# Rework of how the pair logits are scaled by the z layer-norm reciprocal deviation: per-batch evacuation, bulk scaling, and the final batches' statistics

A Trainium2 kernel in raw Bass, reviewed for correctness before it was run.

## The reference

~~~python
import numpy as np
import jax
import jax.numpy as jnp
def _softmax(x, axis=-1):
    return jax.nn.softmax(x, axis=axis)
def _gelu(x):
    return jax.nn.gelu(x, approximate=True)
def _silu(x):
    return jax.nn.silu(x)
def _sigmoid(x):
    return jax.nn.sigmoid(x)
def _layernorm(x, axis=-1, eps=1e-5):
    m = jnp.mean(x, axis=axis, keepdims=True)
    v = jnp.var(x, axis=axis, keepdims=True)
    return (x - m) / jnp.sqrt(v + eps)
def _scatter_add(tgt, idx, src, axis=0):
    return tgt.at[idx].add(src)
def _segment_sum(src, seg, n):
    return jax.ops.segment_sum(src, seg, n)
kernel_name = 'mk_conv_preact_d1_conv_nhwc64_5c4015'
def setup_inputs(seed: int = 0):
    np.random.seed(seed)
    _w = jnp.asarray
    def _rec_inputs():
        import jax
        import jax.numpy as jnp
        _gk = jax.random.key(seed)
        x = -0.0004039 + 1 * jax.random.normal(jax.random.fold_in(_gk, 1), (1, 512, 384, 64), jnp.float32)
        return x
    x = _rec_inputs()
    def _L0_conv_setup():
        import jax, jax.numpy as jnp
        import numpy as np
        INF = 1000000000.0
        EPS = 1e-05
        def layer_norm(x, g, b):
            mu = jnp.mean(x, axis=-1, keepdims=True)
            var = jnp.mean(jnp.square(x - mu), axis=-1, keepdims=True)
            return (x - mu) * jax.lax.rsqrt(var + EPS) * g + b
        key = jax.random.key(seed)
        ks = jax.random.split(key, 12)
        B, S, N = (1, 512, 384)
        c_in, c_hid, c_z, H = (64, 32, 128, 8)
        d = c_hid * H
        sc = lambda fan: 1.0 / np.sqrt(fan)
        return {'m': jax.random.normal(ks[0], (B, S, N, c_in), jnp.float32), 'z': jax.random.normal(ks[1], (B, N, N, c_z), jnp.float32), 'mask': jnp.ones((B, N, N), jnp.float32), 'gamma_m': jnp.ones((c_in,), jnp.float32), 'beta_m': jnp.zeros((c_in,), jnp.float32), 'gamma_z': jnp.ones((c_z,), jnp.float32), 'beta_z': jnp.zeros((c_z,), jnp.float32), 'w_z': jax.random.normal(ks[2], (c_z, H), jnp.float32) * sc(c_z), 'b_z': jnp.zeros((H,), jnp.float32), 'w_v': jax.random.normal(ks[3], (c_in, d), jnp.float32) * sc(c_in), 'b_v': jnp.zeros((d,), jnp.float32), 'w_g': jax.random.normal(ks[4], (c_in, d), jnp.float32) * sc(c_in), 'b_g': jnp.zeros((d,), jnp.float32), 'w_o': jax.random.normal(ks[5], (d, c_in), jnp.float32) * sc(d), 'b_o': jnp.zeros((c_in,), jnp.float32)}
    _L0_conv_all = _L0_conv_setup()
    _L0_conv_in = {k: v for k, v in _L0_conv_all.items() if k in ('z', 'mask', 'gamma_m', 'beta_m', 'gamma_z', 'beta_z', 'w_z', 'b_z', 'w_v', 'b_v', 'w_g', 'b_g', 'w_o', 'b_o', )}
    del _L0_conv_all
    return {
        "x": x,
        "L0_conv_z": _L0_conv_in["z"],
        "L0_conv_mask": _L0_conv_in["mask"],
        "L0_conv_gamma_m": _L0_conv_in["gamma_m"],
        "L0_conv_beta_m": _L0_conv_in["beta_m"],
        "L0_conv_gamma_z": _L0_conv_in["gamma_z"],
        "L0_conv_beta_z": _L0_conv_in["beta_z"],
        "L0_conv_w_z": _L0_conv_in["w_z"],
        "L0_conv_b_z": _L0_conv_in["b_z"],
        "L0_conv_w_v": _L0_conv_in["w_v"],
        "L0_conv_b_v": _L0_conv_in["b_v"],
        "L0_conv_w_g": _L0_conv_in["w_g"],
        "L0_conv_b_g": _L0_conv_in["b_g"],
        "L0_conv_w_o": _L0_conv_in["w_o"],
        "L0_conv_b_o": _L0_conv_in["b_o"],
    }
def reference(x, L0_conv_z, L0_conv_mask, L0_conv_gamma_m, L0_conv_beta_m, L0_conv_gamma_z, L0_conv_beta_z, L0_conv_w_z, L0_conv_b_z, L0_conv_w_v, L0_conv_b_v, L0_conv_w_g, L0_conv_b_g, L0_conv_w_o, L0_conv_b_o):
    import jax
    import jax.numpy as jnp
    def _L0_conv_ref(m, z, mask, gamma_m, beta_m, gamma_z, beta_z, w_z, b_z, w_v, b_v, w_g, b_g, w_o, b_o):
        import jax, jax.numpy as jnp
        import numpy as np
        INF = 1000000000.0
        EPS = 1e-05
        def layer_norm(x, g, b):
            mu = jnp.mean(x, axis=-1, keepdims=True)
            var = jnp.mean(jnp.square(x - mu), axis=-1, keepdims=True)
            return (x - mu) * jax.lax.rsqrt(var + EPS) * g + b
        B, S, N, c_in = m.shape
        H = w_z.shape[-1]
        C = w_v.shape[-1] // H
        zn = layer_norm(z, gamma_z, beta_z)
        logits = jnp.einsum('bqkz,zh->bhqk', zn, w_z) + b_z[None, :, None, None]
        logits = logits + (INF * (mask - 1.0))[:, None, :, :]
        w = jax.nn.softmax(logits, axis=-1)
        mn = layer_norm(m, gamma_m, beta_m)
        v = (mn @ w_v + b_v).reshape(B, S, N, H, C)
        o = jnp.einsum('bhqk,bskhc->bsqhc', w, v)
        g = jax.nn.sigmoid(mn @ w_g + b_g).reshape(B, S, N, H, C)
        out = (o * g).reshape(B, S, N, H * C) @ w_o + b_o
        return out
    def _gn(v, G=32, eps=1e-5):
        B_, H_, W_, C_ = v.shape
        g = v.reshape(B_, H_, W_, G, C_ // G)
        m = jnp.mean(g, axis=(1, 2, 4), keepdims=True)
        s = jnp.var(g, axis=(1, 2, 4), keepdims=True)
        return ((g - m) / jnp.sqrt(s + eps)).reshape(v.shape)
    def _ln_c(v, eps=1e-6):
        m = jnp.mean(v, axis=-1, keepdims=True)
        s = jnp.var(v, axis=-1, keepdims=True)
        return (v - m) / jnp.sqrt(s + eps)
    def _ln_t(v, eps=1e-5):
        m = jnp.mean(v, axis=-1, keepdims=True)
        s = jnp.var(v, axis=-1, keepdims=True)
        return (v - m) / jnp.sqrt(s + eps)
    def _to_tokens(v):
        B_, H_, W_, C_ = v.shape
        return v.reshape(B_, H_ * W_, C_)
    def _from_tokens(t, like):
        return t.reshape(like.shape)
    x = x + _L0_conv_ref(_gn(x), L0_conv_z, L0_conv_mask, L0_conv_gamma_m, L0_conv_beta_m, L0_conv_gamma_z, L0_conv_beta_z, L0_conv_w_z, L0_conv_b_z, L0_conv_w_v, L0_conv_b_v, L0_conv_w_g, L0_conv_b_g, L0_conv_w_o, L0_conv_b_o)
    return x
_drawn_inputs = setup_inputs
def setup_inputs(seed=0):
    import zlib
    import numpy as np
    out = dict(_drawn_inputs(seed))
    spreads = {'L0_conv_gamma_m': (1.0, 0.6),
     'L0_conv_beta_m': (0.0, 0.1),
     'L0_conv_gamma_z': (1.0, 0.6),
     'L0_conv_beta_z': (0.0, 2.0),
     'L0_conv_b_z': (0.0, 2.0),
     'L0_conv_b_v': (0.0, 0.1),
     'L0_conv_b_g': (0.0, 2.0),
     'L0_conv_b_o': (0.0, 0.1)}
    factors = {}
    for name, (base, spread) in spreads.items():
        noise = np.random.default_rng([zlib.crc32(name.encode()), seed]).standard_normal(out[name].shape)
        drawn = base * np.exp(spread * noise) if base else spread * noise
        out[name] = jnp.asarray(drawn.astype(out[name].dtype))
    for name, factor in factors.items():
        out[name] = (out[name] * factor).astype(out[name].dtype)
    return out
~~~

## The kernel before

This version passed the check below.

Parts that the change does not touch are left out, as marked.

~~~python
from contextlib import ExitStack
import concourse.bass as bass
from concourse import mybir
F32 = mybir.dt.float32
F16 = mybir.dt.float16
I32 = mybir.dt.int32
ALU = mybir.AluOpType
ACT = mybir.ActivationFunctionType
AX_X = mybir.AxisListType.X
ABSMAX = bass.bass_isa.ReduceOp.absmax
P = 128
EPS = 1e-5
INF = 1e9
W_SCALE = 2.0 ** 14
W_TARGET = 2.0 ** 7
R = 8
PAIRS = 12
PERIOD = 2 * PAIRS
FIRST = 24
AHEAD = 12
AFTER = 10
def pair_weighted(nc, x, z, mask, gamma_m, beta_m, gamma_z, beta_z, w_z, b_z, w_v, b_v, w_g, b_g, w_o, b_o, out):
    _, S, N, C = x.shape
    CZ = z.shape[-1]
    H = w_z.shape[-1]
    D = w_v.shape[-1]
    HC = D // H
    T = N // P
    NG = S // R
    STEPS = NG * PAIRS
    LOOPS = (STEPS - 41 - FIRST) // PERIOD
    TAIL = FIRST + LOOPS * PERIOD
    assert (T, C, CZ, H, D) == (3, 64, 128, 8, 256)
    ZB = 16
    ITER = 6
    QT_LOOPS = N // (ZB * ITER)
    NB = T * QT_LOOPS * ITER
    XB = 128
    NX = S * N // P // XB
    GRP = 32
    assert NX == T * QT_LOOPS
    BEFORE_X = 4
# ... lines 43 to 47 left out
    with ExitStack() as ctx:
        def sb(name, shape, dt):
            return ctx.enter_context(nc.sbuf_tensor(name, shape, dt))
        def sem(name):
            return ctx.enter_context(nc.semaphore(name))
# ... lines 53 to 92 left out
        wz_g = reg_w[:, 3848:3856]
        z_buf = [reg[:, i * ZB * CZ:(i + 1) * ZB * CZ].rearrange("p (k c) -> p k c", c=CZ)
                 for reg in (reg_x, reg_z) for i in range(3)]
        lraw = sb("lraw", [P, 512], F32)
# ... lines 97 to 116 left out
        eps_c = sb("eps_c", [P, 1], F32)
        eps_z = sb("eps_z", [P, ZB], F32)
        gn_mean = sb("gn_mean", [P, C], F32)
        gn_rstd = sb("gn_rstd", [P, C], F32)
# ... lines 121 to 128 left out
        bank = [ctx.enter_context(nc.psum_tensor(f"bank{i}", [P, 512], F32)) for i in range(8)]
        ps_o = bank[0:2]
        ps_v, ps_g, ps_p = bank[2:4], bank[5], bank[6:8]
        ps_lg, ps_back, ps_w = bank[4], bank[5], bank[6:8]
        par_load = sem("par_load")
        mask_load = sem("mask_load")
# ... lines 135 to 138 left out
        out_store = [sem(f"out_store{i}") for i in range(2)]
        consts = sem("consts")
        dlink = sem("dlink")
        prep_w = sem("prep_w")
        wprod = sem("wprod")
        wmax_ready = sem("wmax_ready")
        wmaxa_ready = sem("wmaxa_ready")
        w_ready = sem("w_ready")
        zt_pe = sem("zt_pe")
        zt_sb = sem("zt_sb")
        lg_pe = sem("lg_pe")
        lg_sb = sem("lg_sb")
        bk_pe = sem("bk_pe")
        bk_sb = sem("bk_sb")
        zst_done = sem("zst_done")
        xst_done = sem("xst_done")
        zvar_ready = sem("zvar_ready")
        zrs_ready = sem("zrs_ready")
        mask_ready = sem("mask_ready")
        soft_in = sem("soft_in")
        esum_inv = sem("esum_inv")
        soft_exp = sem("soft_exp")
        soft_w = sem("soft_w")
        wt_pe = sem("wt_pe")
        wh_sb = sem("wh_sb")
        wl_sb = sem("wl_sb")
        gn_part = sem("gn_part")
        gn_mm = sem("gn_mm")
        gn_var = sem("gn_var")
        gn_std = sem("gn_std")
        gn_ready = sem("gn_ready")
        ln_shifted = sem("ln_shifted")
        ln_scaled = sem("ln_scaled")
        ln_summed = sem("ln_summed")
        ln_mean_ok = sem("ln_mean_ok")
        ln_centred = sem("ln_centred")
        ln_squared = sem("ln_squared")
# ... lines 176 to 198 left out
        loop_start = [0]
        def passes(eng, t, body):
            ends = t == T - 1
            body(0, True, False)
            loop_start[0] = 1
            with eng.Fori(1, QT_LOOPS - ends) as i:
                body(i, False, False)
            loop_start[0] = 0
            if ends:
                body(QT_LOOPS - 1, False, True)
        def steps(eng, step):
            for c in range(-AHEAD, FIRST):
                step(0, c)
            with eng.Fori(0, LOOPS) as it:
                for c in range(FIRST, FIRST + PERIOD):
                    step(it, c)
            for c in range(FIRST, FIRST + STEPS + AFTER - TAIL):
                step(LOOPS, c)
        def exists(it, c, shift):
            return not isinstance(it, int) or 0 <= PERIOD * it + c + shift < STEPS
        def ln_group(c, ahead, ahead_1):
            if c == -ahead_1:
                return 1
            return (c + ahead) // PAIRS + 1 if c + ahead >= PAIRS and (c + ahead) % PAIRS == 0 else None
        def wait(eng, s, it, per, n):
            if isinstance(it, int):
                if per * it + n > 0:
                    eng.wait_ge(s, per * it + n)
            else:
                assert per * loop_start[0] + n > 0
                eng.wait_ge(s, it * per + n)
        def divide_sum(eng, t, half):
            hs = slice(4 * half, 4 * half + 4)
            return eng.tensor_tensor(lg[:, t, hs, :], lg[:, t, hs, :],
                                     einv[:, hs].unsqueeze(2).broadcast_to([P, 4, N]), op=ALU.mult)
        @block.sync
        def _(sp):
            sp.dma_start(wvg[:, 0:D], w_v).then_inc(par_load, 16)
            sp.dma_start(wvg[:, D:2 * D], w_g).then_inc(par_load, 16)
            sp.dma_start(bvg[:, 0:D], b_v.rearrange("(a n) -> a n", a=1)).then_inc(par_load, 16)
            sp.dma_start(bvg[:, D:2 * D], b_g.rearrange("(a n) -> a n", a=1)).then_inc(par_load, 16)
            sp.dma_start(wo[:, :, :], w_o.rearrange("(a p) n -> p a n", a=2)).then_inc(par_load, 16)
            sp.dma_start(wz[:, :], w_z).then_inc(par_load, 16)
            sp.dma_start(vec[:, 0:1], gamma_z.rearrange("(p a) -> p a", a=1)).then_inc(par_load, 16)
            sp.dma_start(vec[:, 1:2], beta_z.rearrange("(p a) -> p a", a=1)).then_inc(par_load, 16)
            sp.dma_start(vec[0:C, 2:3], gamma_m.rearrange("(p a) -> p a", a=1)).then_inc(par_load, 16)
            sp.dma_start(vec[0:C, 3:4], beta_m.rearrange("(p a) -> p a", a=1)).then_inc(par_load, 16)
            sp.dma_start(brow[:, 0:H], b_z.rearrange("(a n) -> a n", a=1)).then_inc(par_load, 16)
            sp.dma_start(brow[:, H:H + C], b_o.rearrange("(a n) -> a n", a=1)).then_inc(par_load, 16)
            def at(n, size):
                return n * size if isinstance(n, int) else sp.snap(n * size)
            def load_z(k, slot):
                sp.dma_start(z_buf[slot], z_flat[:, bass.ds(k, ZB), :]).then_inc(z_load[slot], 16)
            def load_chunk(f):
                sp.dma_start(xch.rearrange("p n g e -> p (n g e)"), x_flat[:, bass.ds(f, XB * C)])\
                  .then_inc(xc_load, 16)
            def feed(i):
                for b in range(ITER):
                    if b == BEFORE_X:
                        f, taken = at(i + 1, XB * C), at(i + 1, 1)
                        sp.wait_ge(xst_done, taken)
                        load_chunk(f)
                    k = at((i + 1) * ITER + b, ZB)
                    turned, measured = at(i * ITER + (b + 1), 4), at(i * ITER + (b + 1), 1)
                    sp.wait_ge(zt_pe, turned)
                    sp.wait_ge(zst_done, measured)
                    load_z(k, b)
            for n in range(ITER):
                if n == BEFORE_X:
                    load_chunk(0)
                load_z(n * ZB, n)
            with sp.Fori(0, T * QT_LOOPS - 1) as i:
                feed(i)
            def load_x(row, slot):
                sp.dma_start(xa[:, slot, :, :].rearrange("p (s t) c -> p s (t c)", t=T),
                             x_rows[:, bass.ds(row, R), :]).then_inc(xa_load[slot], 16)
            def load_res(row, slot):
                sp.dma_start(ob[:, slot, :, :, :].rearrange("p s t c -> p s (t c)"),
                             x_rows[:, bass.ds(row, R), :]).then_inc(res_load[slot], 16)
            sp.wait_ge(zt_pe, 4 * (NB - 3))
            sp.wait_ge(zst_done, NB - 3)
            load_x(0, 0)
            load_x(R, 1)
# ... lines 282 to 297 left out
            def step(it, c):
# ... lines 299 to 306 left out
                if c % 12 == 8 and exists(it, c, 16):
# ... lines 308 to 312 left out
                    if exists(it, c, 16 + PERIOD):
                        load_x(count(it, 2 * R, (m + 2) * R), m % 2)
                if c % 12 == 9 and exists(it, c, -21):
                    n = (c - 21) // PAIRS
                    row, ended = count(it, 2 * R, n * R), count(it, 2 * T, T * (n + 1))
                    sp.wait_ge(fin_sb, ended)
                    sp.dma_start(out_rows[:, bass.ds(row, R), :],
                                 ob[:, n % 2, :, :, :].rearrange("p s t c -> p s (t c)"))\
                      .then_inc(out_store[n % 2], 16)
                if c % 12 == 11 and exists(it, c, 1) and exists(it, c, -23):
                    n = (c - 23) // PAIRS
                    row, stored = count(it, 2 * R, (n + 2) * R), count(it, 16, 16 * (n // 2 + 1))
# ... lines 325 to 330 left out
        def _(pool):
# ... lines 332 to 349 left out
            pool.memset(wzc[:, :], 0.0).then_inc(consts, 1)
            pool.memset(eps_c[:, :], EPS).then_inc(consts, 1)
            pool.memset(eps_z[:, :], CZ * EPS).then_inc(consts, 1)
            pool.memset(mhalf[:, :], -0.5).then_inc(consts, 1)
            pool.wait_ge(wmax_ready, 1)
            pool.partition_all_reduce(wmaxa[:, :], wmax[:, :], P, ABSMAX).then_inc(wmaxa_ready, 1)
            mean_b = gn_mean[:, :].unsqueeze(1).broadcast_to([P, R * T, C])
            rstd_b = gn_rstd[:, :].unsqueeze(1).broadcast_to([P, R * T, C])
            bo_b = bzo[:, H:H + C].unsqueeze(1).broadcast_to([P, R * T, C])
            lnm_b = ln_mean[:, :].unsqueeze(2).broadcast_to([P, R * T, C])
            lnr_b = ln_rstd[:, :].unsqueeze(2).broadcast_to([P, R * T, C])
            def shift(it, e):
                a = xa[:, e, :, :]
                wait(pool, xa_load[e], it, 16, 16)
                pool.tensor_tensor(a, a, mean_b, op=ALU.subtract).then_inc(ln_shifted, 1)
            def z_rstd(i, t, b):
                n = t * QT_LOOPS * ITER + b
                wait(pool, zst_done, i, ITER, n + 1)
                wait(pool, zrs_ready, i, ITER, n - 1)
                keys = bass.ds(i * (ITER * ZB) + b * ZB, ZB)
                pool.tensor_tensor(zvar[:, b % 2, :], zst[:, keys, 2], eps_z[:, :], op=ALU.add).then_inc(zvar_ready, 1)
                wait(pool, zvar_ready, i, ITER, n + 1)
                if t:
                    wait(pool, bk_sb, i, ITER, n - QT_LOOPS * ITER + 1)
                pool.tensor_tensor(zrs[:, keys], zvar[:, b % 2, :],
                                   mhalf[:, 0:ZB], op=ALU.pow).then_inc(zrs_ready, 1)
            pool.dma_start(mk[:, :], mask_rows[:, 0, :]).then_inc(mask_load, 16)
            for t in range(T):
                def scale(i, first, last, t=t):
                    for b in range(ITER):
                        if last and b == BEFORE_X:
                            pool.wait_ge(zt_pe, 4 * (NB - 3))
                            pool.wait_ge(zst_done, NB - 3)
                            for e in range(2):
                                pool.memset(xs[:, e, :, :, C - 1:C], 1.0).then_inc(xs_const, 1)
                                pool.memset(xs[:, e, :, :, 2 * C - 1:2 * C], 0.0).then_inc(xs_const, 1)
                            pool.wait_ge(gn_ready, 2)
                            shift(0, 0)
                        z_rstd(i, t, b)
                        if first and t and b in (2, 3):
                            half = b - 2
                            pool.wait_ge(esum_inv, 2 * (t - 1) + half + 1)
                            divide_sum(pool, t - 1, half).then_inc(soft_w, 1)
                            if half == 0:
                                pool.wait_ge(soft_in, 2 * t)
                                pool.dma_start(mk[:, :], mask_rows[:, t, :]).then_inc(mask_load, 16)
                passes(pool, t, scale)
            def normalise(it, e):
                a = xa[:, e, :, :]
                wait(pool, ln_shifted, it, 2, e + 1)
                pool.tensor_tensor(a, a, rstd_b, op=ALU.mult).then_inc(ln_scaled, 1)
                wait(pool, ln_mean_ok, it, 2, e + 1)
                pool.tensor_tensor(a, a, lnm_b, op=ALU.subtract).then_inc(ln_centred, 1)
                wait(pool, ln_var_ok, it, 2, e + 1)
                pool.tensor_tensor(ln_rstd[:, :], ln_var[:, :], mhalf[:, :], op=ALU.pow).then_inc(ln_rstd_ok, 1)
                wait(pool, ln_rstd_ok, it, 2, e + 1)
                pool.tensor_tensor(a, a, lnr_b, op=ALU.mult).then_inc(ln_normed, 1)
                wait(pool, xhi_done, it, 2, e + 1)
                lo = xs[:, e, :, :, C:2 * C - 1].rearrange("p t s c -> p s t c")
# ... lines 409 to 411 left out
            def residual(it, e):
                r = ob[:, e, :, :, :].rearrange("p s t c -> p (s t) c")
                wait(pool, res_load[e], it, 16, 16)
                pool.tensor_tensor(r, r, bo_b, op=ALU.add).then_inc(res_ready, 1)
            normalise(0, 0)
            shift(0, 1)
# ... lines 418 to 428 left out
        def _(act):
            def exponentials(t, half):
                act.wait_ge(soft_in, 2 * t + half + 1)
                for h in range(4 * half, 4 * half + 4):
                    act.activation(lg[:, t, h, :], lg[:, t, h, :], ACT.Exp, bias=nmax[:, h:h + 1],
                                   accum_out=esum[:, h:h + 1]).then_inc(soft_exp, 1)
            def weights_hi(t, half):
                for k in range(T):
                    w = (2 * t + half) * T + k
                    act.wait_ge(wt_pe, w + 1)
                    act.activation(wth[:, k, 4 * half:4 * half + 4, t * P:(t + 1) * P],
                                   ps_w[w % 2][:, :].rearrange("p (h q) -> p h q", h=4), ACT.Copy)\
                       .then_inc(wh_sb, 1)
            for t in range(T):
                def turn(i, first, last, t=t):
                    for b in range(ITER + 1):
                        n = t * QT_LOOPS * ITER + b
                        if b < ITER:
                            wait(act, lg_pe, i, ITER, n - 1)
# ... lines 448 to 450 left out
                        if b:
                            wait(act, lg_pe, i, ITER, n)
                            wait(act, bk_pe, i, ITER, n - 1)
                            act.activation(lraw[:, :], ps_lg[:, :], ACT.Copy).then_inc(lg_sb, 1)
                        if first and t:
                            if b in (2, 3):
                                exponentials(t - 1, b - 2)
                            if b == 6:
                                weights_hi(t - 1, 0)
                                weights_hi(t - 1, 1)
                        if last and b == 6:
                            act.wait_ge(gn_var, 1)
                            act.activation(gn[:, 5, :], gn[:, 4, :], ACT.Sqrt).then_inc(gn_std, 1)
                passes(act, t, turn)
            def square(m):
                act.activation(sq, xa[:, m % 2, :, :], ACT.Square).then_inc(ln_squared, 1)
            def store_hi(m):
                act.activation(xs[:, m % 2, :, :, 0:C - 1].rearrange("p t s c -> p s t c"),
                               xa[:, m % 2, :, 0:C - 1].rearrange("p (s t) c -> p s t c", t=T), ACT.Copy)\
                   .then_inc(xhi_done, 1)
            exponentials(T - 1, 0)
            act.wait_ge(ln_centred, 1)
            square(0)
            exponentials(T - 1, 1)
            weights_hi(T - 1, 0)
            act.wait_ge(ln_normed, 1)
            store_hi(0)
            weights_hi(T - 1, 1)
            def step(it, c):
                two = lambda off: (off % PERIOD) // PAIRS
                if exists(it, c, 12):
                    q = c + 12
                    t, sp_ = q % PAIRS // 4, q % 4
                    wait(act, v_pe, it, PERIOD, q + 1)
                    if q % PAIRS == 0:
                        wait(act, o_pe, it, PERIOD, q - PAIRS)
                    act.activation(vh[:, two(q), t, :, 2 * sp_:2 * sp_ + 2, :].rearrange("p h s c -> p s h c"),
                                   ps_v[q % 2][:, :].rearrange("p (s h c) -> p s h c", s=2, h=H), ACT.Copy)\
                       .then_inc(vh_sb, 1)
# ... lines 490 to 504 left out
                m = ln_group(c, 10, 6)
                if m and exists(it, c, 22):
                    wait(act, ln_centred, it, 2, m + 1)
                    square(m)
                m = ln_group(c, 6, 1)
                if m and exists(it, c, 18):
                    wait(act, ln_normed, it, 2, m + 1)
                    for t in range(T):
# ... lines 513 to 516 left out
        def _(dve):
            links = [0]
            def link(ins):
                ins.then_inc(dlink, 1)
                links[0] += 1
# ... lines 522 to 526 left out
            dve.tensor_copy(beta_sel[:, 2 * C - 1:2 * C], vec[0:C, 3:4])
            dve.tensor_scalar(wvg_g[:, :], wvg[:, :], vec[0:C, 2:3], None, ALU.mult)
            dve.tensor_scalar(wz_g[:, :], wz[:, :], vec[:, 0:1], None, ALU.mult)
            dve.tensor_scalar(beta_zb[:, :], mean_m[:, :], float(P), vec[:, 1:2], ALU.mult, ALU.mult)\
               .then_inc(prep_w, 1)
            dve.wait_ge(wprod, 1)
            dve.tensor_scalar(wzc[:, 0:H], bank[7][:, 0:H], float(CZ) ** 0.5, None, ALU.mult)
            dve.tensor_copy(bzo[:, :], bank[7][:, H:2 * H + C])
            link(dve.tensor_copy(wfull[:, :], bank[6][:, :]))
            for i in range(2):
                dve.tensor_reduce(wmax[:, i:i + 1], wfull[:, i * D:(i + 1) * D], axis=AX_X, op=ALU.max,
# ... lines 538 to 540 left out
            dve.wait_ge(wmaxa_ready, 1)
            link(dve.tensor_scalar(wmaxa[:, :], wmaxa[:, :], 1e-30, None, ALU.max))
            link(dve.tensor_scalar(wpow[:, :].bitcast(I32), wmaxa[:, :].bitcast(I32), 0x7F800000, None,
                                   ALU.bitwise_and))
            link(dve.reciprocal(wscale[:, :], wpow[:, :]))
            dve.tensor_scalar(wback[:, :], wpow[:, :], 1.0 / W_TARGET, None, ALU.mult)
            link(dve.tensor_scalar(wscale[:, :], wscale[:, :], W_TARGET, None, ALU.mult))
            dve.tensor_tensor(oscale[:, :], wback[:, 0:1], wback[:, 2:3], op=ALU.mult)
            for i in range(2):
                dve.tensor_scalar(wvg_hi[:, i * D:(i + 1) * D], wfull[:, i * D:(i + 1) * D], wscale[:, i:i + 1],
                                  None, ALU.mult)
            link(dve.tensor_scalar(wo_hi[:, :, :], wo[:, :, :], wscale[:, 2:3], None, ALU.mult))
            for i in range(2):
                dve.scalar_tensor_tensor(wvg_lo[:, i * D:(i + 1) * D], wfull[:, i * D:(i + 1) * D],
                                         wscale[:, i:i + 1], wvg_hi[:, i * D:(i + 1) * D], ALU.mult, ALU.subtract)
            dve.scalar_tensor_tensor(wo_lo[:, :, :], wo[:, :, :], wscale[:, 2:3], wo_hi[:, :, :],
                                     ALU.mult, ALU.subtract).then_inc(w_ready, 1)
            def group_norm():
                cnt = 2 * NX
                dve.wait_ge(xst_done, NX)
                dve.wait_ge(zt_pe, 4 * (NB - 2))
                dve.wait_ge(zst_done, NB - 2)
                link(dve.tensor_reduce(gn[:, 0, :], xst3[:, :, :, 1], axis=AX_X, op=ALU.add))
                link(dve.tensor_scalar(gn[:, 0, :], gn[:, 0, :], 1.0 / cnt, None, ALU.mult))
                dve.tensor_copy(gn[:, 1, :], gn[:, 0, :]).then_inc(gn_part, 1)
                link(dve.tensor_tensor(tmp, xst3[:, :, :, 1], gn[:, 0, :].unsqueeze(2).broadcast_to([P, GRP, cnt]),
                                       op=ALU.subtract))
                link(dve.tensor_tensor(tmp, tmp, tmp, op=ALU.mult))
                link(dve.tensor_reduce(gn[:, 2, :], tmp, axis=AX_X, op=ALU.add))
                link(dve.tensor_reduce(gn[:, 3, :], xst3[:, :, :, 2], axis=AX_X, op=ALU.add))
                link(dve.scalar_tensor_tensor(gn[:, 2, :], gn[:, 2, :], float(XB), gn[:, 3, :], ALU.mult, ALU.add))
                dve.wait_ge(gn_mm, 1)
                for e in range(2):
                    dve.tensor_copy(gn_mean[:, :].rearrange("p (g e) -> p g e", e=2)[:, :, e], ps_w[1][:, 0:GRP])
                link(dve.tensor_tensor(gn[:, 3, :], gn[:, 0, :], ps_w[1][:, 0:GRP], op=ALU.subtract))
                link(dve.tensor_tensor(gn[:, 3, :], gn[:, 3, :], gn[:, 3, :], op=ALU.mult))
                dve.scalar_tensor_tensor(gn[:, 2, :], gn[:, 2, :], 1.0 / (cnt * XB), gn[:, 3, :],
                                         ALU.mult, ALU.add).then_inc(gn_part, 1)
                dve.wait_ge(gn_mm, 2)
                dve.tensor_scalar(gn[:, 4, :], ps_w[1][:, GRP:2 * GRP], EPS, None, ALU.add).then_inc(gn_var, 1)
                dve.wait_ge(gn_std, 1)
                link(dve.reciprocal(gn[:, 3, :], gn[:, 5, :]))
                for e in range(2):
                    dve.tensor_copy(gn_rstd[:, :].rearrange("p (g e) -> p g e", e=2)[:, :, e], gn[:, 3, :])\
                       .then_inc(gn_ready, 1)
            LO_AT = (16, 18, 21, 24, 27, 30)
            def mask_term(t):
                dve.wait_ge(mask_load, 16 * (t + 1))
                dve.tensor_scalar(mk[:, :], mk[:, :], -1.0, INF, ALU.add, ALU.mult).then_inc(mask_ready, 1)
            def biased(t, half):
                hs = slice(4 * half, 4 * half + 4)
                dve.wait_ge(bk_sb, (t + 1) * QT_LOOPS * ITER)
                dve.wait_ge(mask_ready, t + 1)
                for h in range(4 * half, 4 * half + 4):
                    last = dve.scalar_tensor_tensor(lg[:, t, h, :], lg[:, t, h, :], bzo[:, h:h + 1], mk[:, :],
                                                    ALU.add, ALU.add)
                link(last)
                dve.tensor_reduce(nmax[:, hs], lg[:, t, hs, :], axis=AX_X, op=ALU.max, negate=True)\
                   .then_inc(soft_in, 1)
            def normalised(t, half):
                hs = slice(4 * half, 4 * half + 4)
                dve.wait_ge(soft_exp, H * t + 4 * half + 4)
                if t:
                    dve.wait_ge(soft_w, 2 * t)
                link(dve.reciprocal(einv[:, hs], esum[:, hs]))
                last = dve.tensor_scalar(einv[:, hs], einv[:, hs], W_SCALE, None, ALU.mult)
                last.then_inc(esum_inv, 1)
                if t == T - 1:
                    dve.wait_ge(esum_inv, 2 * t + half + 1)
                    divide_sum(dve, t, half).then_inc(soft_w, 1)
            def weights_lo(w):
                t, half, k = w // (2 * T), w // T % 2, w % T
                dve.wait_ge(wh_sb, w + 1)
                at = (slice(None), k, slice(4 * half, 4 * half + 4), slice(t * P, (t + 1) * P))
                dve.tensor_tensor(wtl[at], ps_w[w % 2][:, :].rearrange("p (h q) -> p h q", h=4), wth[at],
                                  op=ALU.subtract).then_inc(wl_sb, 1)
            for t in range(T):
                def measure(i, first, last, t=t):
                    def z_stats(b):
                        n = t * QT_LOOPS * ITER + b
                        wait(dve, z_load[b], i, 16, 16 * (n // ITER + 1))
                        for k in range(0, ZB, 2):
                            ins = dve.bn_stats(zst[:, bass.ds(i * (ITER * ZB) + (b * ZB + k), 2), :]
                                               .rearrange("p k s -> p (k s)"),
                                               z_buf[b][:, k:k + 2, :].rearrange("p k c -> p c k"))
                        ins.then_inc(zst_done, 1)
                    def keep_logits(b):
                        n = t * QT_LOOPS * ITER + b
                        wait(dve, bk_pe, i, ITER, n + 1)
                        wait(dve, zrs_ready, i, ITER, n + 1)
                        keys = bass.ds(i * (ITER * ZB) + b * ZB, ZB)
                        dve.tensor_tensor(
                            lg[:, t, :, keys].rearrange("p h (j k) -> p h j k", k=4),
                            ps_back[:, :].rearrange("p (k j h) -> p h j k", k=4, j=4)[:, 0:H, :, :],
                            zrs[:, keys].rearrange("p (j k) -> p j k", k=4).unsqueeze(1)
                            .broadcast_to([P, H, 4, 4]), op=ALU.mult).then_inc(bk_sb, 1)
                    weave = first and t
                    for b in range(BEFORE_X):
                        if weave and b == 0:
                            mask_term(t - 1)
                        z_stats(b)
                        if b >= 2:
                            keep_logits(b - 2)
                        if weave:
                            (biased if b < 2 else normalised)(t - 1, b % 2)
                    m = t * QT_LOOPS
                    wait(dve, xc_load, i, 16, 16 * (m + 1))
                    for g in range(GRP):
                        ins = dve.bn_stats(xst[:, g, bass.ds(i + m, 1), :].rearrange("p x s -> p (x s)"),
                                           xch[:, :, g, :])
                        if g in (4, 10):
                            keep_logits(2 + g // 10)
                        if weave and g in LO_AT:
                            weights_lo((t - 1) * 2 * T + LO_AT.index(g))
                    ins.then_inc(xst_done, 1)
                    if last:
                        group_norm()
                    for b in range(BEFORE_X, ITER):
                        z_stats(b)
                        if b == ITER - 1:
                            keep_logits(b - 1)
                    keep_logits(ITER - 1)
                passes(dve, t, measure)
            def mean_of(m):
                dve.tensor_reduce(ln_sum[:, :], xa[:, m % 2, :, :], axis=AX_X, op=ALU.add).then_inc(ln_summed, 1)
            def variance_of(m):
                dve.tensor_reduce(ln_ssq[:, :], sq, axis=AX_X, op=ALU.add).then_inc(ln_ssummed, 1)
            def mean_out():
                dve.tensor_scalar(ln_mean[:, :], ln_sum[:, :], 1.0 / C, None, ALU.mult).then_inc(ln_mean_ok, 1)
            def variance_out():
                dve.tensor_scalar(ln_var[:, :], ln_ssq[:, :], 1.0 / C, EPS, ALU.mult, ALU.add)\
                   .then_inc(ln_var_ok, 1)
            mask_term(T - 1)
            biased(T - 1, 0)
            dve.wait_ge(ln_scaled, 1)
            mean_of(0)
            dve.wait_ge(ln_summed, 1)
            mean_out()
            biased(T - 1, 1)
            normalised(T - 1, 0)
            dve.wait_ge(ln_squared, 1)
            variance_of(0)
            dve.wait_ge(ln_ssummed, 1)
            variance_out()
            normalised(T - 1, 1)
            for w in range(2 * T * (T - 1), 2 * T * T):
                weights_lo(w)
            def step(it, c):
                two = lambda off: (off % PERIOD) // PAIRS
                if exists(it, c, -1):
                    q, f, hp = c - 1, (c - 1) // 4, (c - 1) % 4
                    wait(dve, ghi_sb, it, PERIOD, q + 1)
                    cols = slice(hp % 2 * C, (hp % 2 + 1) * C)
                    dve.tensor_tensor(gh[:, f % 2, hp // 2, 1, :, cols], gated[:, q % 2, :, :],
                                      gh[:, f % 2, hp // 2, 0, :, cols], op=ALU.subtract).then_inc(glo_sb, 1)
# ... lines 696 to 702 left out
                if exists(it, c, 0):
# ... lines 704 to 707 left out
                    wait(dve, glo_sb, it, PERIOD, q - 1)
                    heads = slice(2 * hp * (D // H), (2 * hp + 2) * (D // H))
                    dve.scalar_tensor_tensor(gated[:, q % 2, :, :],
                                             ps_o[q % 2][:, :].rearrange("p (s n) -> p s n", s=R), 1.0 / W_SCALE,
                                             gate[:, f % 2, :, heads], ALU.mult, ALU.mult).then_inc(gated_sb, 1)
                if c % 4 == 0 and exists(it, c, -12):
                    f = c // 4 - 3
                    t, n = f % T, f // T
# ... lines 716 to 718 left out
                    dve.scalar_tensor_tensor(o, ps_p[f % 2][:, :].rearrange("p (s c) -> p s c", s=R), oscale[:, 0:1], o,
                                             ALU.mult, ALU.add).then_inc(fin_sb, 1)
                m = ln_group(c, 12, 10)
                if m and exists(it, c, 24):
                    wait(dve, ln_scaled, it, 2, m + 1)
                    mean_of(m)
                    wait(dve, ln_summed, it, 2, m + 1)
                    mean_out()
                m = ln_group(c, 9, 5)
                if m and exists(it, c, 21):
                    wait(dve, ln_squared, it, 2, m + 1)
                    variance_of(m)
# ... lines 731 to 734 left out
        def _(pe):
# ... lines 736 to 746 left out
            pe.wait_ge(w_ready, 1)
            def turn_weights(t, half):
                pe.wait_ge(soft_w, 2 * t + half + 1)
                for k in range(T):
                    w = (2 * t + half) * T + k
                    if w >= 2:
                        pe.wait_ge(wl_sb, w - 1)
                    for j in range(4):
                        blk = lg[:, t, 4 * half + j, :].rearrange("p (k t) -> p t k", t=T)[:, k, :]
                        last = nc.tensor.transpose(ps_w[w % 2][:, j * P:(j + 1) * P], blk, ident[:, :])
                    last.then_inc(wt_pe, 1)
            for t in range(T):
                def logits(i, first, last, t=t):
                    for b in range(ITER + 2):
                        n = t * QT_LOOPS * ITER + b
# ... lines 762 to 769 left out
                        if b >= 2:
                            wait(pe, lg_sb, i, ITER, n - 1)
                            wait(pe, bk_sb, i, ITER, n - 2)
                            for k in range(4):
                                ins = nc.tensor.transpose(ps_back[:, k * P:(k + 1) * P],
# ... lines 775 to 795 left out
            turn_weights(T - 1, 1)
            pe.wait_ge(bk_sb, NB)
            def step(it, c):
                two = lambda off: (off % PERIOD) // PAIRS
                def average(hh):
# ... lines 801 to 808 left out
                    if hh == 1:
                        last.then_inc(o_pe, 1)
                def project(it, q, ps, done, free, buffers, off):
                    if not exists(it, q, 0):
# ... lines 813 to 816 left out
                    for s in range(2):
                        x_t = xt[:, two(q), q % PAIRS // 4, 2 * (q % 4) + s, :]
                        mm(ps[:, s * D:(s + 1) * D], x_t, wvg_hi[:, off:off + D], start=True, stop=False)
                        last = mm(ps[:, s * D:(s + 1) * D], x_t, wvg_lo[:, off:off + D], start=False, stop=True)
                    last.then_inc(done, 1)
                if exists(it, c, 0):
                    wait(pe, gated_sb, it, PERIOD, c - 1)
# ... lines 824 to 831 left out
                if exists(it, c, -8):
# ... lines 833 to 837 left out
                    for row in range(2 * (q % 4), 2 * (q % 4) + 2):
                        o = ps_p[f % 2][:, row * C:(row + 1) * C]
                        for a in range(2):
# ... lines 841 to 843 left out
                            last = mm(o, g_lo, wo_hi[:, a, :], start=False, stop=a == 1)
                    last.then_inc(p_pe, 1)
            steps(pe, step)
_INS = ["x"] + ["L0_conv_" + n for n in ("z", "mask", "gamma_m", "beta_m", "gamma_z", "beta_z", "w_z", "b_z",
                                         "w_v", "b_v", "w_g", "b_g", "w_o", "b_o")]
def kernel(**inputs):
# ... lines 850 to 854 left out
    for name in _INS:
        a = np.ascontiguousarray(inputs[name])
        arrays[f"in_{name}"] = a
        args.append(nc.dram_tensor(f"in_{name}", a.shape, mybir.dt.from_np(a.dtype), kind="ExternalInput").ap())
    args.append(nc.dram_tensor("out", arrays["in_x"].shape, F32, kind="ExternalOutput").ap())
# ... lines 860 to 862 left out
~~~

## The change

The change takes the multiplication by `zrs` out of the per-batch evacuation of `ps_back`, so `keep_logits` becomes a plain copy that no longer waits for the Pool engine. The scaling is done once per query tile by `divide_std`. Pool does it for the first two tiles at the start of the next tile's pass, and Vector does it for the last tile. The last two batches' reciprocal deviations move from Pool to a ScalarE square root and a Vector reciprocal, so Pool's group-norm work no longer delays them.

~~~diff
--- before.py
+++ after.py
@@ -153,8 +153,11 @@
         zst_done = sem("zst_done")
         xst_done = sem("xst_done")
         zvar_ready = sem("zvar_ready")
         zrs_ready = sem("zrs_ready")
+        zlast_var = sem("zlast_var")
+        zlast_std = sem("zlast_std")
+        lg_scaled = sem("lg_scaled")
         mask_ready = sem("mask_ready")
         soft_in = sem("soft_in")
         esum_inv = sem("esum_inv")
         soft_exp = sem("soft_exp")
@@ -226,8 +229,12 @@
                     eng.wait_ge(s, per * it + n)
             else:
                 assert per * loop_start[0] + n > 0
                 eng.wait_ge(s, it * per + n)
+        def divide_std(eng, t, half):
+            hs = slice(4 * half, 4 * half + 4)
+            return eng.tensor_tensor(lg[:, t, hs, :], lg[:, t, hs, :],
+                                     zrs.unsqueeze(1).broadcast_to([P, 4, N]), op=ALU.mult)
         def divide_sum(eng, t, half):
             hs = slice(4 * half, 4 * half + 4)
             return eng.tensor_tensor(lg[:, t, hs, :], lg[:, t, hs, :],
                                      einv[:, hs].unsqueeze(2).broadcast_to([P, 4, N]), op=ALU.mult)
@@ -368,15 +375,19 @@
                 wait(pool, zrs_ready, i, ITER, n - 1)
                 keys = bass.ds(i * (ITER * ZB) + b * ZB, ZB)
                 pool.tensor_tensor(zvar[:, b % 2, :], zst[:, keys, 2], eps_z[:, :], op=ALU.add).then_inc(zvar_ready, 1)
                 wait(pool, zvar_ready, i, ITER, n + 1)
-                if t:
-                    wait(pool, bk_sb, i, ITER, n - QT_LOOPS * ITER + 1)
                 pool.tensor_tensor(zrs[:, keys], zvar[:, b % 2, :],
                                    mhalf[:, 0:ZB], op=ALU.pow).then_inc(zrs_ready, 1)
             pool.dma_start(mk[:, :], mask_rows[:, 0, :]).then_inc(mask_load, 16)
             for t in range(T):
                 def scale(i, first, last, t=t):
+                    if first and t:
+                        pool.wait_ge(bk_sb, t * QT_LOOPS * ITER)
+                        pool.wait_ge(zrs_ready, t * QT_LOOPS * ITER)
+                        for half in range(2):
+                            divide_std(pool, t - 1, half).then_inc(lg_scaled, 1)
+                        pool.wait_ge(lg_scaled, 2 * t)
                     for b in range(ITER):
                         if last and b == BEFORE_X:
                             pool.wait_ge(zt_pe, 4 * (NB - 3))
                             pool.wait_ge(zst_done, NB - 3)
@@ -384,11 +395,12 @@
                                 pool.memset(xs[:, e, :, :, C - 1:C], 1.0).then_inc(xs_const, 1)
                                 pool.memset(xs[:, e, :, :, 2 * C - 1:2 * C], 0.0).then_inc(xs_const, 1)
                             pool.wait_ge(gn_ready, 2)
                             shift(0, 0)
-                        z_rstd(i, t, b)
-                        if first and t and b in (2, 3):
-                            half = b - 2
+                        if not last or b < BEFORE_X:
+                            z_rstd(i, t, b)
+                        if first and t and b in (1, 2):
+                            half = b - 1
                             pool.wait_ge(esum_inv, 2 * (t - 1) + half + 1)
                             divide_sum(pool, t - 1, half).then_inc(soft_w, 1)
                             if half == 0:
                                 pool.wait_ge(soft_in, 2 * t)
@@ -467,8 +479,10 @@
             def store_hi(m):
                 act.activation(xs[:, m % 2, :, :, 0:C - 1].rearrange("p t s c -> p s t c"),
                                xa[:, m % 2, :, 0:C - 1].rearrange("p (s t) c -> p s t c", t=T), ACT.Copy)\
                    .then_inc(xhi_done, 1)
+            act.wait_ge(zlast_var, 1)
+            act.activation(zvar, zvar, ACT.Sqrt).then_inc(zlast_std, 1)
             exponentials(T - 1, 0)
             act.wait_ge(ln_centred, 1)
             square(0)
             exponentials(T - 1, 1)
@@ -588,10 +602,15 @@
                 dve.wait_ge(mask_load, 16 * (t + 1))
                 dve.tensor_scalar(mk[:, :], mk[:, :], -1.0, INF, ALU.add, ALU.mult).then_inc(mask_ready, 1)
             def biased(t, half):
                 hs = slice(4 * half, 4 * half + 4)
-                dve.wait_ge(bk_sb, (t + 1) * QT_LOOPS * ITER)
                 dve.wait_ge(mask_ready, t + 1)
+                if t < T - 1:
+                    dve.wait_ge(lg_scaled, 2 * t + half + 1)
+                else:
+                    dve.wait_ge(bk_sb, NB)
+                    dve.wait_ge(zrs_ready, NB - ITER + BEFORE_X)
+                    link(divide_std(dve, t, half))
                 for h in range(4 * half, 4 * half + 4):
                     last = dve.scalar_tensor_tensor(lg[:, t, h, :], lg[:, t, h, :], bzo[:, h:h + 1], mk[:, :],
                                                     ALU.add, ALU.add)
                 link(last)
@@ -626,15 +645,13 @@
                         ins.then_inc(zst_done, 1)
                     def keep_logits(b):
                         n = t * QT_LOOPS * ITER + b
                         wait(dve, bk_pe, i, ITER, n + 1)
-                        wait(dve, zrs_ready, i, ITER, n + 1)
-                        keys = bass.ds(i * (ITER * ZB) + b * ZB, ZB)
-                        dve.tensor_tensor(
-                            lg[:, t, :, keys].rearrange("p h (j k) -> p h j k", k=4),
-                            ps_back[:, :].rearrange("p (k j h) -> p h j k", k=4, j=4)[:, 0:H, :, :],
-                            zrs[:, keys].rearrange("p (j k) -> p j k", k=4).unsqueeze(1)
-                            .broadcast_to([P, H, 4, 4]), op=ALU.mult).then_inc(bk_sb, 1)
+                        dve.tensor_copy(
+                            lg[:, t, :, bass.ds(i * (ITER * ZB) + b * ZB, ZB)]
+                            .rearrange("p h (j k) -> p h j k", k=4),
+                            ps_back[:, :].rearrange("p (k j h) -> p h j k", k=4, j=4)[:, 0:H, :, :])\
+                           .then_inc(bk_sb, 1)
                     weave = first and t
                     for b in range(BEFORE_X):
                         if weave and b == 0:
                             mask_term(t - 1)
@@ -656,11 +673,9 @@
                     if last:
                         group_norm()
                     for b in range(BEFORE_X, ITER):
                         z_stats(b)
-                        if b == ITER - 1:
-                            keep_logits(b - 1)
-                    keep_logits(ITER - 1)
+                        keep_logits(b)
                 passes(dve, t, measure)
             def mean_of(m):
                 dve.tensor_reduce(ln_sum[:, :], xa[:, m % 2, :, :], axis=AX_X, op=ALU.add).then_inc(ln_summed, 1)
             def variance_of(m):
@@ -670,8 +685,15 @@
             def variance_out():
                 dve.tensor_scalar(ln_var[:, :], ln_ssq[:, :], 1.0 / C, EPS, ALU.mult, ALU.add)\
                    .then_inc(ln_var_ok, 1)
             mask_term(T - 1)
+            dve.wait_ge(zrs_ready, NB - ITER + BEFORE_X)
+            zlast = slice(N - (ITER - BEFORE_X) * ZB, N)
+            dve.wait_ge(zst_done, NB)
+            dve.tensor_scalar(zvar.rearrange("p b k -> p (b k)"), zst[:, zlast, 2], CZ * EPS, None, ALU.add)\
+               .then_inc(zlast_var, 1)
+            dve.wait_ge(zlast_std, 1)
+            link(dve.reciprocal(zrs[:, zlast], zvar.rearrange("p b k -> p (b k)")))
             biased(T - 1, 0)
             dve.wait_ge(ln_scaled, 1)
             mean_of(0)
             dve.wait_ge(ln_summed, 1)
~~~

## The check

The check is the build for the chip, then a run in the instruction-level simulator with its race detector on. The run must end, and the outputs must be finite and agree with the reference within bounds. The ways it can end:

A. it passes
B. a data race: two accesses to the same memory (SBUF, PSUM or DRAM) that nothing orders, a PSUM bank conflict among them
C. a semaphore race: a wait that different increments can meet, or an increment or clear that is not ordered with a wait and can change what the wait sees
D. deadlock or hang: instructions wait on each other for ever, whether the build finds the cycle, the simulator stops, or the run times out
E. NaN or inf turns up in an output or on the way
F. wrong values: finite, but they differ from the reference by more than the check allows
G. a read of memory that was never written or still holds another tile's data, or an access out of bounds
H. the build refuses the kernel: no space, an operand or instruction that the hardware rules do not allow, or a check of the builder such as low-precision accumulation
I. the chip stops the program with an error

## The review, before the run

Constants: T=3, QT_LOOPS=4, ITER=6, NB=72, so there are 24 batches per tile. Batch n of tile t uses keys `16*(n%24)` onward of `zst`, `zrs` and `lg[:, t]`. `zst` and `zrs` have one copy, reused by every tile.

**`zst` (least trusted).** DVE writes it in `z_stats`. Pool reads it in `z_rstd` (`zst[:, keys, 2]`). The forward order is `wait(pool, zst_done, i, ITER, n + 1)`. The reverse order, Pool's read before DVE's rewrite in the next tile, had no wait of its own. It came from `wait(dve, zrs_ready, i, ITER, n + 1)` in `keep_logits`, which the change deletes.

- In the old code DVE had seen `zrs_ready >= 24` before batch 24.
- In the new code the first trip of t=1 runs `mask_term(0)`, then `z_stats(0)`, then `biased(0, 0)`. Only `biased` waits on `lg_scaled`, which follows Pool's `zrs_ready >= 24`.
- `z_stats(0)` at n=24 rewrites `zst[:, 0:16, :]`, which Pool read at n=0.
- `mask_term(0)` waits for `mask_load >= 16`. Pool issued that DMA before any `z_rstd`, so it orders nothing here.
- `z_load[0] >= 80` leads to SP, which waits on `zt_pe` (PE) and `zst_done` (DVE). The visible PE and ACT waits on this path never involve Pool's `z_rstd`, and their omitted lines have no reason to.
- In tile 0, Pool increments only `zvar_ready` and `zrs_ready`, and no other engine now waits on those before n=24.

No chain orders Pool's read at n=0 before DVE's write at n=24. The Trainium skill's architecture overview says engines run their own streams and synchronise only through semaphores, so Pool being far ahead in practice is not an order. This is a write-after-read race.

The later batches are covered. From n=25 on, `lg_scaled >= 1` has been seen. At n=48, `mask_load >= 32` comes from a DMA that Pool issues after finishing the n=24 read.

**`zrs`.** Pool's rewrite in tile t follows `pool.wait_ge(lg_scaled, 2 * t)`, so its own bulk reads have ended. Removing the `bk_sb` wait in `z_rstd` is safe because DVE no longer reads `zrs` per batch. Vector's write of keys 352..383 follows `zrs_ready >= 70`.

**`lg`.** Pool waits for `bk_sb` at 24t before scaling tile t-1. `biased` waits for `lg_scaled` at 2t+half+1. The last tile waits for `bk_sb >= 72` and links `divide_std`. Safe.

**Counts.** Pool skips two `z_rstd` calls, so `zrs_ready` ends at 70, and `NB - ITER + BEFORE_X` is 70. `keep_logits` runs for 0,1, then 2,3, then 4,5, so `bk_sb` reaches 72. `lg_scaled` reaches 4.

**Final statistics.** `zvar` holds 2 x 16 values and `zlast` is 352:384. `zlast_var` and `zlast_std` order Vector, ScalarE and Vector. `CZ * EPS` keeps the square root positive, and the reciprocal replaces pow(-0.5) on the same quantity.

**Deadlock.** In the first trip of t=1, Pool needs 24 copies, all made in tile 0. `biased(0, 0)` then waits for Pool, which needs nothing later from DVE. Pool's wait on `esum_inv` at b=1 is met by DVE at b=2, which waits on ScalarE and PE but not on the blocked `z_rstd(2)`. `keep_logits(4)` needs only copies 0..3 and z batch 5's load. ScalarE's `zlast_var` wait comes after its last logits copy. No cycle found.

**PSUM.** `ps_back` is still guarded by `bk_pe` and `bk_sb`, and the copy keeps the old access pattern. `divide_std` touches only SBUF, so the bar on PSUM operands for Pool does not concern it.

**Unseen.** The definitions of `zst`, `zrs` and `zvar` are left out. If they share a region with later buffers, their longer lives add another way to race.

A 0.23, B 0.66, C 0.01, D 0.03, E 0.01, F 0.02, G 0.01, H 0.03, I 0.00

Forecast: B

## The result

The version failed with a data race.

~~~text
RaceCondition: Single-core race (core 0)
WRITE(reg_o) without proper synchronization with prior op READ(reg_o) which is Pool instruction #27, but this WRITE is only synchronized with Pool instructions through #24.
Prior Instruction I-521 :  PL TensorTensor wait:S[zst_done]>=1 out=[dt.float32@reg_o_set+2688:[[3072, 128], [1, 16]]] in=[dt.float32@reg_o_set+2:[[3072, 128], [3, 16]], dt.float32@eps_z_set:[[16, 128], [1, 16]]] op=AluOpType.add  update:S[zvar_ready]++1
Current Instruction I-3642 : DVE BNStats wait:S[z_load0]>=80 out=[dt.float32@reg_o_set:[[3072, 128], [1, 6]]] in=[dt.float32@reg_x_set:[[6144, 128], [1, 128], [128, 2]]] 
~~~

## The repair

A later version passed the same check. Against the failing version:

~~~diff
--- before.py
+++ after.py
@@ -632,18 +632,20 @@
                 dve.wait_ge(wh_sb, w + 1)
                 at = (slice(None), k, slice(4 * half, 4 * half + 4), slice(t * P, (t + 1) * P))
                 dve.tensor_tensor(wtl[at], ps_w[w % 2][:, :].rearrange("p (h q) -> p h q", h=4), wth[at],
                                   op=ALU.subtract).then_inc(wl_sb, 1)
             for t in range(T):
                 def measure(i, first, last, t=t):
                     def z_stats(b):
                         n = t * QT_LOOPS * ITER + b
                         wait(dve, z_load[b], i, 16, 16 * (n // ITER + 1))
+                        if t:
+                            wait(dve, zvar_ready, i, ITER, n - QT_LOOPS * ITER + 1)
                         for k in range(0, ZB, 2):
                             ins = dve.bn_stats(zst[:, bass.ds(i * (ITER * ZB) + (b * ZB + k), 2), :]
                                                .rearrange("p k s -> p (k s)"),
                                                z_buf[b][:, k:k + 2, :].rearrange("p k c -> p c k"))
                         ins.then_inc(zst_done, 1)
                     def keep_logits(b):
                         n = t * QT_LOOPS * ITER + b
                         wait(dve, bk_pe, i, ITER, n + 1)
                         dve.tensor_copy(
~~~

## Why

**The fault.** `zst` has one copy, and each query tile writes it again. DVE writes it in `z_stats`. Pool reads it in `z_rstd`, through `zst[:, keys, 2]`. The forward order, write then read, is `wait(pool, zst_done, i, ITER, n + 1)`. The reverse order, Pool's read before the next tile's write, never had a wait of its own. It rested on this line in `keep_logits`:

`wait(dve, zrs_ready, i, ITER, n + 1)`

In the old code DVE ran that wait for every batch of tile 0, so it had seen `zrs_ready >= 24` before it reached batch 24. Pool raises `zrs_ready` only after its own wait on `zvar_ready`, so every tile-0 read of `zst` had finished by then. The change makes `keep_logits` a plain copy and removes the wait. The data dependence it served has gone, but it had also been protecting `zst`.

**How the message arises.** With 24 batches per tile, the first trip of t=1 starts at n=24.

- The named write waits on `S[z_load0]>=80`. That is `16 * (n // ITER + 1)` = 16 * (24 // 6 + 1) = 80 with b=0. It writes 6 words from `reg_o_set+0`, the three statistics of keys 0 and 1, so it is the first `bn_stats` of batch 24.
- The named read waits on `S[zst_done]>=1`, so it is Pool's add for n=0. It starts at `reg_o_set+2` with step 3 and count 16, and so reads words 2, 5, 8 and on.
- Words 2 and 5 belong to both accesses.

In code order, that trip runs `mask_term(0)`, then `z_stats(0)`, then `biased(0, 0)`. The new wait on `lg_scaled`, which follows Pool's `zrs_ready >= 24`, is inside `biased`, one step too late. `mask_term(0)` waits for `mask_load >= 16`, and Pool issues that DMA before its first `z_rstd`. The message agrees: DVE is ordered behind Pool only through #24, and the read is #27.

In the visible lines only this batch is exposed. From n=25 on, `lg_scaled >= 1` has been seen. Before n=48, `mask_load >= 32` comes from a DMA that Pool issues after its n=24 read, and from n=49 on `lg_scaled >= 3`, which follows Pool's `zrs_ready >= 48`, has been seen.

**The repair.** `z_stats` gains, for t > 0, `wait(dve, zvar_ready, i, ITER, n - QT_LOOPS * ITER + 1)`. In running batch numbers this asks for a count of batch - 23, which is 1 at batch 24. `zvar_ready` is raised by the very add that reads `zst`, once per batch and in Pool's program order. Reaching that count therefore means that the read of the same keys one tile earlier has completed. This is a real order, so it cures the race and does not merely quiet the checker.

The counts fit. The largest value asked for is 48, at batch 71. Pool raises the semaphore 70 times, because the change skips its last two `z_rstd` calls. The wait cannot close a cycle in the visible code, because the Pool add it needs reads a DVE batch 24 places earlier, and the Pool waits ahead of that add are met by DVE work that comes before the new wait.

Both added lines serve this fault. For batches other than 24 the wait repeats an order that other waits already gave. The repaired version keeps all the rest of the change and passes, so the bulk scaling, the ScalarE square root and the counts were not at fault.

**Not settled.** The evidence does not show which Pool instruction is #24. It also does not show whether a wait at batch 24 alone would pass; that was not run.

## On a chip

The missing order is real on a chip too: the Trainium skill's architecture overview says engines run independently and synchronise only through semaphores, so a Pool that lagged 24 batches could take the next tile's variance for up to 16 keys and give finite wrong logits. In tile 0's loop Pool has only two 16-element operations per batch, so such a lag looks unlikely from the code. No chip run is shown.

## The review in hindsight

The forecast was right, and so was the place. The deciding step was to ask what else the deleted wait had ordered: "It came from `wait(dve, zrs_ready, i, ITER, n + 1)` in `keep_logits`, which the change deletes." The review then walked the first trip of t=1 in code order, found `z_stats(0)` ahead of `biased(0, 0)`, and tried each remaining path from Pool to DVE. The tool named the same pair: the read at n=0, and the write that waits for `z_load` at 80.

One step rested on an assumption. The review said of the PE and ACT paths that "their omitted lines have no reason to" involve Pool's `z_rstd`. The message bears that out, because it finds no path beyond Pool #24.

## What to carry to other kernels

When a wait is deleted because its consumer no longer needs the data, list every buffer whose reuse that wait also ordered, above all single-copy buffers rewritten on the next pass. For each one, find the reader's completion semaphore and check that the next writer waits on it, or on something ordered behind it, before its first write, in code order within the trip. A replacement wait placed one call after that write leaves that write exposed unless some other wait orders it; here it was the first batch of the second tile. The most direct signal is the one raised by the reading instruction itself.
